# A change to a kernel

A Trainium2 kernel in raw Bass. Each change is traced through the code before it is run; then its result is given, and at the end why.

## The inputs

From the reference program:

~~~python
kernel_name = 'mk_gnn_resnorm_d4_gnn_r8_89de73'
~~~

The reference program's inputs, by name, type and shape:

~~~text
x: float32 [12500, 64]
src: int32 [200000]
dst: int32 [200000]
edge_type_33: int32 [200000]
edge_weight1: float32 [200000, 1]
L0_gnn_relation_emb: float32 [32, 64]
L1_gnn_msg_W: float32 [2, 64, 129]
L1_gnn_msg_b: float32 [2, 64]
L1_gnn_gru_Wih: float32 [2, 192, 64]
L1_gnn_gru_bih: float32 [2, 192]
L1_gnn_gru_Whh: float32 [2, 192, 64]
L1_gnn_gru_bhh: float32 [2, 192]
L2_gnn_W1_l: float32 [64, 16]
L2_gnn_b1: float32 [16]
L2_gnn_W1_r: float32 [64, 16]
L2_gnn_W2_l: float32 [16, 64]
L2_gnn_b2: float32 [64]
L2_gnn_W2_r: float32 [16, 64]
L3_gnn_W1_l: float32 [128, 64]
L3_gnn_b1: float32 [128]
L3_gnn_W1_r: float32 [128, 64]
L3_gnn_W2_l: float32 [64, 128]
L3_gnn_b2: float32 [64]
L3_gnn_W2_r: float32 [64, 128]
~~~

## The kernel

This version passes the check below. Parts that the changes do not touch are left out, as marked.

~~~python
import concourse.bass as bass
from concourse import mybir
from contextlib import ExitStack
FP32 = mybir.dt.float32
BF16 = mybir.dt.bfloat16
I32 = mybir.dt.int32
I16 = mybir.dt.int16
ALU = mybir.AluOpType
ACT = mybir.ActivationFunctionType
AX = mybir.AxisListType
P = 128
D = 64
N = 12500
NB = -(-N // P)
LAST = N - (NB - 1) * P
E = 200000
EP, EC = 125, E // 125
R = 32
G = 32
QG = G // 4
GROUPS = 52
TILES = GROUPS * G
assert TILES >= E // P + NB and GROUPS % 2 == 0
ITERS = GROUPS // 2
W = D + 2
TW = 100
C_EE, C_NE, C_A, C_PP = 96, 97, 98, 99
RW = D + 2
CH = 5
HC = 40
NCH = HC // CH
GITERS = EC // HC // 2
KB = 7
NITERS = NB // KB
# ... lines 35 to 42 left out
def build(nc, a, out):
    ctx = ExitStack()
    with ctx:
        def sb(name, shape, dt=FP32):
# ... lines 47 to 53 stand in the diff
        xs = sb("xs", [P, NB, D])
        acc = sb("acc", [P, NB, W])
        tab = sb("tab", [P, NB, TW])
        rows = sb("rows", [P, 2, G, TW])
        onehot = sb("onehot", [P, 2, G, P])
        head0 = sb("head0", [P, G, TW])
        rel0 = sb("rel0", [P, G, RW])
        msg = sb("msg", [P, G, W])
# ... lines 62 to 67 left out
        degree = sb("degree", [P, NB, 2])
# ... lines 69 to 75 stand in the diff
        relT = sb("relT", [D, R])
        relblk = sb("relblk", [P, 4, RW])
# ... lines 78 to 90 left out
        flat_rows = rows[:, :, :, :].rearrange("p a b c -> p (a b c)")
        big = flat_rows[:, 0:NB * D].rearrange("p (b d) -> p b d", d=D)
        y = tab[:, :, :].rearrange("p a b -> p (a b)")[:, 0:NB * D].rearrange("p (b d) -> p b d", d=D)
# ... lines 94 to 103 stand in the diff
        start_f = flat_rows[:, 3000:3000 + CH * NB].rearrange("p (c b) -> p c b", b=NB)
        count_f = flat_rows[:, 3500:3500 + CH * NB].rearrange("p (c b) -> p c b", b=NB)
        bucket = flat_rows[:, 4000:4000 + 6 * NB].rearrange("p (k b) -> p k b", b=NB)
        bucket_i = flat_rows.bitcast(I32)[:, 4600:4600 + 2 * NB].rearrange("p (k b) -> p k b", b=NB)
# ... lines 108 to 116 stand in the diff
            at[0] += KB * width
            return v
# ... lines 119 to 145 stand in the diff
        for n in range(4):
            for m in ("blk_staged", "blk_transposed", "blk_copied", "blk_mid", "blk_mid_kept", "blk_made", "blk_act", "blk_act2", "blk_back"):
                S[m, n + 10] = sem(f"{m}_{n}")
        block = ctx.enter_context(nc.Block())
        EPB = 5
        def over(v, w):
            return v.unsqueeze(2).to_broadcast([v.shape[0], v.shape[1], w])
        def meet(eng, k):
            eng.drain().then_inc(arrived, 1)
            eng.wait_ge(arrived, EPB * k)
# ... lines 156 to 166 stand in the diff
        slot = iter(range(SLOTS))
# ... lines 168 to 171 left out
        PA, PB, MS, EW, EO, SQ, RS = (run(n) for n in (2, 2, 2, 4, 4, 2, 2))
        OM, KC, XY, DD, DC, U1, U2, U3, A1, B1 = (run(1)[:, 0, :] for _ in range(10))
# ... lines 174 to 209 stand in the diff
                             block_rows[k].rearrange("k t -> (k t)").unsqueeze(0)).then_inc(loads, 16)
                n += 1
                sp.wait_ge(loads, n * 16)
# ... lines 213 to 223 stand in the diff
                sp.dma_start(dst.rearrange("(b p) c -> p b c", p=P), srcv).then_inc(stores, 16)
                stored += 16
                sp.wait_ge(stores, stored)
            load_rowoff(0)
            sp.wait_ge(S["q_kept", 0], NITERS)
# ... lines 229 to 231 left out
            sp.wait_ge(S["q_kept", 1], NITERS)
# ... lines 233 to 267 left out
            for l in range(2):
# ... lines 269 to 273 left out
                if l == 0:
                    sp.wait_ge(S["blk_back", 12], NITERS + 1)
                    store_table(table_lin, xs[:, :, :])
                    meet(sp, BN["c0b"])
                else:
                    sp.wait_ge(S["blk_back", 13], NITERS + 1)
                    sp.dma_start(out[0:(NB - 1) * P, :].rearrange("(b p) d -> p b d", p=P), xs[:, 0:NB - 1, :]).then_inc(stores, 16)
                    sp.dma_start(out[(NB - 1) * P:N, :], xs[0:LAST, NB - 1, :]).then_inc(stores, 16)
                    stored += 32
                    sp.wait_ge(stores, stored)
# ... lines 284 to 290 stand in the diff
                    for h in range(2):
                        await_reg(pool, "pool", S["staged", k], 2 * i + (h + 1))
                        for c in range(HC):
# ... lines 294 to 308 stand in the diff
                        in_offset=bass.IndirectOffsetOnAxis(ap=pay[:, h, t, 0:1], axis=0)).then_inc(S["gathered", m][h], 16)
            def mix(m, g, h):
                hd, rl = head[h][:, :, 0:D], rel[h][:, :, 0:D]
# ... lines 312 to 318 stand in the diff
                    gather(m, 0, 0)
# ... lines 320 to 342 left out
            for l in range(2):
                run_pass(4 + 2 * l)
                meet(pool, BN[f"c{l}a"])
                run_pass(5 + 2 * l)
# ... lines 347 to 394 stand in the diff
                    nc.tensor.transpose(ps_sel[q % 2][:, j * P:j * P + P], onehot[:, h, 4 * q + j, :], ident[:, :])
                nc.tensor.transpose(ps_type[q % 2], type_hot[:, h, 4 * q:4 * q + 4, :].rearrange("p a b -> p (a b)"),
                                    ident[:, :]).then_inc(S["transposed", m], 1)
            def fetch(m, g, h, q):
                pe.load(regs, rowoff[0:1, 1, bass.ds(g * G + 4 * q, 4)])
                await_reg(pe, "pe", S["fetch_copied", m], g * QG + (q + 1))
                await_reg(pe, "pe", S["sel_copied", m], g * QG + (q + 1))
# ... lines 402 to 405 left out
                nc.tensor.matmul(ps_rel[q % 2][:, 0:4 * RW], type_t[:, q % 2, :],
# ... lines 407 to 413 stand in the diff
                    fetch(m, g, h, q - 1)
                fetch(m, g, h, QG - 1)
            def sum_group(m, g, h):
                hyp = m < 2
# ... lines 418 to 429 stand in the diff
                    with pe.Fori(0, ITERS - 1) as i:
# ... lines 431 to 436 left out
                    sum_group(m, GROUPS - 1, 1)
# ... lines 438 to 444 stand in the diff
            def gru(t):
                s = 10 + t
                def turn_blocks(step, h):
# ... lines 448 to 450 left out
                    for j in range(KB):
                        last = nc.tensor.transpose(bank[2 + j // 4][0:D + 3, (j % 4) * P:(j % 4) * P + P], st_xs[h][:, j, :], ident[:, :])
                    last.then_inc(S["blk_transposed", s], 1)
# ... lines 454 to 477 left out
            def conv(l):
                s = 12 + l
                with pe.Fori(0, NITERS) as i:
                    await_reg(pe, "pe", S["blk_staged", s], i + 1)
                    for j in range(KB):
                        last = nc.tensor.transpose(bank[j // 4][:, (j % 4) * P:(j % 4) * P + P], st_u[:, j, :], ident[:, :])
                    last.then_inc(S["blk_transposed", s], 1)
                    await_reg(pe, "pe", S["blk_copied", s], i + 1)
                    for j in range(KB):
                        last = nc.tensor.matmul(bank[2 + j // 4][:, (j % 4) * P:(j % 4) * P + P], w_c1[:, l, :], st_uT[:, j, :],
                                                start=True, stop=True)
                    last.then_inc(S["blk_mid", s], 1)
                    await_reg(pe, "pe", S["blk_mid_kept", s], i + 1)
                    for j in range(KB):
# ... lines 492 to 498 stand in the diff
            meet(pe, BN["hop0"])
# ... lines 500 to 508 left out
            for l in range(2):
# ... lines 510 to 512 left out
                run_pass(5 + 2 * l)
# ... lines 514 to 523 stand in the diff
                    nc.scalar.activation(relblk[:, :, D + 1], relblk[:, :, D], ACT.Sqrt)
                nc.scalar.activation(stat[:, 1, :], stat[:, 0, :], ACT.Sqrt).then_inc(S["norms_done", k], 1)
# ... lines 526 to 535 stand in the diff
                    meet(act, BN[f"pass{m}"])
                    return
                act.sem_inc(S["fetch_copied", m], 2)
                def steps(g, h):
                    def copy_sel(q):
                        await_reg(act, "act", S["transposed", m], g * QG + (q + 1))
                        nc.scalar.copy(sel_t[:, q % 2, :], ps_sel[q % 2][:, :])
                        nc.scalar.copy(type_t[:, q % 2, :], ps_type[q % 2]).then_inc(S["sel_copied", m], 1)
                    def copy_fetch(q):
                        await_reg(act, "act", S["fetched", m], g * QG + (q + 1))
# ... lines 546 to 657 left out
        def _(dve):
            V = nc.vector
            def tt(o, x, y_, op, last=True):
                r = V.tensor_tensor(o, x, y_, op)
                if last:
                    dve.drain()
                return r
            def ts(o, x, c1, op1, c2=None, op2=None):
                if op2 is None:
                    V.tensor_scalar(o, x, c1, None, op1)
                else:
                    V.tensor_scalar(o, x, c1, c2, op1, op2)
                dve.drain()
            def stt(o, x, c, y_, o1, o2):
                V.scalar_tensor_tensor(out=o, in0=x, scalar=c, in1=y_, op0=o1, op1=o2)
                dve.drain()
            def recip(o, x):
                V.reciprocal(o, x)
                dve.drain()
# ... lines 677 to 730 stand in the diff
                V.tensor_copy(bucket_i[:, 0, :], bucket[:, 2, :])
# ... lines 732 to 741 left out
                for c in range(1, CH):
                    tt(start_f[:, c, :], start_f[:, c - 1, :], count_f[:, c - 1, :], ALU.add)
# ... lines 744 to 791 stand in the diff
                ts(stat[:, 1, :], stat[:, 1, :], MIN_NORM, ALU.max)
                dve.drain().then_inc(S["norms_asked", k], 1)
                dve.wait_ge(S["norms_done", k], 2)
                recip(stat[:, 3, :], stat[:, 1, :])
                tt(stat[:, 4, :], stat[:, 2, :], stat[:, 3, :], ALU.mult)
                V.tensor_copy(tab[:, :, C_NE], stat[:, 1, :])
# ... lines 798 to 809 stand in the diff
                dve.drain().then_inc(S["asked", m], 1)
# ... lines 811 to 816 left out
            def messages(m, g, h, between, meanwhile):
                t_, hd, rl, hot_ = rows[:, h, :, :], head[h], rel[h], type_hot[:, h, :, :]
# ... lines 819 to 973 left out
# ... lines 974 to 1000 stand in the diff
                messages(m, 2 * i + h, h, between, meanwhile)
# ... lines 1002 to 1009 stand in the diff
                    with dve.Fori(0, ITERS - 1) as i:
# ... lines 1011 to 1014 left out
                else:
                    with dve.Fori(0, ITERS) as i:
                        for h in range(2):
# ... lines 1018 to 1024 stand in the diff
# ... lines 1025 to 1032 left out
            def layernorm(v, ask_s, done_s, done_n):
# ... lines 1034 to 1038 left out
                dve.drain().then_inc(ask_s, 1)
# ... lines 1040 to 1053 stand in the diff
            V.memset(flat_rel[:, 0:7 * P], 0.0)
            dve.drain().then_inc(cleared, 1)
# ... lines 1056 to 1161 left out
    x["iota"] = _np.tile(_np.arange(P, dtype=_np.float32), (P, 1))
# ... lines 1163 to 1173 left out
~~~

## The check

Each version is built for the chip and then run in the instruction-level simulator with its race detector on. The run must end, and the outputs must be finite and agree with the reference within bounds. A version can fail by a data race, a semaphore race, a deadlock, NaN or inf, wrong values, a read of memory that it has not written, or a refusal by the build. The simulator fills memory that was never written with NaN and refuses most reads of bytes that still belong to an earlier tile.

## Change 1, to the kernel above

~~~diff
--- before.py
+++ after.py
@@ -47,7 +47,7 @@
             return ctx.enter_context(nc.sbuf_tensor(name, shape, dt))
         def sem(name):
             return ctx.enter_context(nc.semaphore(name))
-        payload = [nc.dram_tensor(f"payload_{k}", (TILES * P, 4), I32, kind="Internal").ap() for k in ("src", "dst")]
+        payload = [nc.dram_tensor(f"payload_{k}", (TILES * P + P, 4), I32, kind="Internal").ap() for k in ("src", "dst")]
         block_rows = [nc.dram_tensor(f"block_rows_{k}", (2, TILES), I16, kind="Internal").ap() for k in ("src", "dst")]
         table_hyp = nc.dram_tensor("table_hyp", (NB * P, TW), FP32, kind="Internal").ap()
         table_lin = nc.dram_tensor("table_lin", (NB * P, D), FP32, kind="Internal").ap()
@@ -69,7 +69,6 @@
         stat = sb("stat", [P, 6, NB])
         iota = sb("iota", [P, P])
         ident = sb("ident", [P, P])
-        iota_bf = sb("iota_bf", [P, NB], BF16)
         before = sb("before", [P, P], BF16)
         notbefore = sb("notbefore", [P, P], BF16)
         ones_bf = sb("ones_bf", [P, P], BF16)
@@ -94,10 +93,11 @@
         flat_hot = onehot[:, :, :, :].rearrange("p a b c -> p (a b c)")
         hist = flat_hot.bitcast(BF16)[0:EP, 0:2 * HC * NB].rearrange("p (h c b) -> p h c b", h=2, b=NB)
         flat_tab = tab[:, :, :].rearrange("p a b -> p (a b)")
-        edges_in = flat_tab.bitcast(I32)[0:EP, 0:4 * EC].rearrange("p (k c) -> p k c", k=4)
-        stage = flat_rows.bitcast(I32)[0:EP, 0:2 * HC * 4].rearrange("p (h c k) -> p h c k", h=2, k=4)
-        keyf = flat_rows.bitcast(BF16)[0:EP, 800:800 + EC]
-        addr = flat_rows.bitcast(I32)[0:EP, 2100:2100 + 2 * HC].rearrange("p (h c) -> p h c", h=2)
+        edges_in = acc[:, :, :].rearrange("p a b -> p (a b)").bitcast(I32)[0:EP, 0:4 * EC].rearrange("p (k c) -> p k c", k=4)
+        later = flat_hot.bitcast(BF16)[0:EP, 2 * HC * NB:4 * HC * NB].rearrange("p (h c b) -> p h c b", h=2, b=NB)
+        stage = flat_rows.bitcast(I32)[:, 0:2 * HC * 4].rearrange("p (h c k) -> p h c k", h=2, k=4)
+        keyf = [flat_rows.bitcast(BF16)[0:EP, 800 + EC * k:800 + EC * k + EC] for k in range(2)]
+        addr = flat_rows.bitcast(I32)[:, 2100:2100 + 2 * HC].rearrange("p (h c) -> p h c", h=2)
         posf = flat_rows[0:EP, 2200:2200 + HC]
         posi = flat_rows.bitcast(I32)[0:EP, 2250:2250 + 4 * HC].rearrange("p (k c) -> p k c", k=4)
         picked = flat_rows[0:EP, 2500:2500 + CH * NB].rearrange("p (c b) -> p c b", b=NB)
@@ -108,9 +108,16 @@
         TPP = TILES // P
         tile_no = flat_rows[:, 4800:4800 + TPP]
         tile_blk = flat_rows[:, 4820:4820 + TPP]
-        tile_off = flat_rows.bitcast(I16)[:, 2 * 4840:2 * 4840 + 2 * TPP].rearrange("p (k t) -> p k t", k=2)
+        tile_off = [flat_rows.bitcast(I16)[:, 2 * (4840 + 20 * k):2 * (4840 + 20 * k) + 2 * TPP].rearrange("p (k t) -> p k t", k=2)
+                    for k in range(2)]
         tile_cmp = flat_rows[:, 4900:4900 + TPP * NB].rearrange("p (t b) -> p t b", b=NB)
-        fill = msg[:, :, :].rearrange("p a b -> p (a b)").bitcast(I32)[:, 0:G * 4].rearrange("p (t k) -> p t k", k=4)
+        flat_msg = msg[:, :, :].rearrange("p a b -> p (a b)")
+        fill = flat_msg.bitcast(I32)[:, 0:G * 4].rearrange("p (t k) -> p t k", k=4)
+        rel_sq = flat_msg[:, 512:512 + 4 * D].rearrange("p (a b) -> p a b", b=D)
+        early = head0[:, :, :].rearrange("p t c -> p (t c)")
+        key_early = early.bitcast(I32)[0:EP, 0:EC]
+        type_early = early.bitcast(BF16)[0:EP, 2 * EC:3 * EC]
+        none_early = early.bitcast(BF16)[0:EP, 3 * EC:4 * EC]
         hot = flat_hot
         def part(width, at=[0]):
             v = hot[:, at[0]:at[0] + KB * width].rearrange("p (b c) -> p b c", c=width)
@@ -119,27 +126,38 @@
         st_us, st_xs = [part(P), part(P)], [part(D + 3), part(D + 3)]
         st_uT, st_xT, st_hT, st_g, st_o = part(P), part(P), part(P), part(256), part(D)
         st_u = st_us[0]
+        HB = NB // 2
+        sq_early = flat_hot[:, 4000:4000 + HB * D].rearrange("p (b d) -> p b d", d=D)
+        q_in = [flat_hot[:, 4000:4000 + KB * P].rearrange("p (b c) -> p b c", c=P), st_u]
+        q_turned = [flat_hot[:, 5000:5000 + KB * P].rearrange("p (b c) -> p b c", c=P), st_uT]
         bank = [ctx.enter_context(nc.psum_tensor(f"bank{i}", [P, 512], FP32)) for i in range(8)]
         ps_sel, ps_rel, ps_head, ps_sum = bank[0:2], bank[2:4], bank[4:6], bank[6:8]
         ps_type = [b[:, 3 * P:4 * P] for b in ps_sum]
+        ps_iota = bank[2][:, 3 * P:4 * P]
+        ps_total = [bank[0], bank[3]]
+        ps_q = [(bank[4], bank[5], bank[6]), (bank[0], bank[1], bank[2])]
         tick = {k: sem(f"tick_{k}") for k in ("sp", "pool", "dve", "act", "pe")}
         arrived = sem("arrived")
         loads = sem("loads")
+        consts_here = sem("consts_here")
+        src_here = sem("src_here")
+        edges_here = sem("edges_here")
+        filled = sem("filled")
         stores = sem("stores")
         cleared = sem("cleared")
         x_again = sem("x_again")
         S = {}
         for k in range(2):
-            for n in ("hist_counted", "start_ready", "ranked", "rank_read", "staged", "hot_ready"):
+            for n in ("hist_counted", "count_hot", "start_ready", "ranked", "rank_read", "staged", "hot_ready"):
                 S[n, k] = sem(f"{n}_{k}")
             S["sent", k] = [sem(f"sent_{k}_{h}") for h in range(2)]
             for n in ("norms_asked", "norms_done", "q_staged", "q_transposed", "q_copied", "q_made", "q_kept"):
                 S[n, k] = sem(f"{n}_{k}")
+        loaded = [sem(f"loaded_{h}") for h in range(2)]
+        hot_made, rows_free, accumulated, scattered = (sem(x) for x in ("hot_made", "rows_free", "accumulated", "scattered"))
+        LOADED, HOT, FREE, ADDED, SUMMED = ITERS * 16, GROUPS, GROUPS + 2, GROUPS * QG + 2, GROUPS * QG
         for n in range(PASSES):
-            S["loaded", n] = [sem(f"loaded_{n}_{h}") for h in range(2)]
             S["gathered", n] = [sem(f"gathered_{n}_{h}") for h in range(2)]
-            for m in ("hot_made", "rows_free", "accumulated", "scattered"):
-                S[m, n] = sem(f"{m}_{n}")
             if n < 2:
                 for m in ("transposed", "sel_copied", "fetched", "fetch_copied", "asked", "answered", "coefficients", "mixed"):
                     S[m, n] = sem(f"{m}_{n}")
@@ -156,11 +174,10 @@
         def await_reg(eng, who, s, v):
             eng.wait_ge(s, v)
             eng.sem_inc(tick[who], 1)
-        pv = [p.rearrange("(g q t) k -> g q t k", q=P, t=G) for p in payload]
-        B_CONST, B_G = 1, [2, 3]
-        b_next = 4
+        pv = [p[0:TILES * P, :].rearrange("(g q t) k -> g q t k", q=P, t=G) for p in payload]
+        b_next = 1
         BN = {}
-        for name in ("x", "prep0", "pass0", "hop0", "pass1", "hop1", "tab2", "pass2", "gru0", "pass3", "gru1",
+        for name in ("prep0", "pass0", "hop0", "pass1", "hop1", "tab2", "pass2", "gru0", "pass3", "gru1",
                      "pass4", "c0a", "pass5", "c0b", "pass6", "c1a", "pass7", "c1b"):
             BN[name] = b_next
             b_next += 1
@@ -174,36 +191,29 @@
         @block.sync
         def _(sp):
             n = 0
-            for k, name in enumerate(("src", "dst", "edge_type_33")):
-                sp.dma_start(edges_in[:, k, :], a[name]).then_inc(loads, 16)
-                n += 1
-            sp.dma_start(edges_in[:, 3, :].bitcast(FP32), a["edge_weight1"]).then_inc(loads, 16)
+            sp.dma_start(edges_in[:, 0, :], a["src"]).then_inc(src_here, 16)
             for t, name in ((iota, "iota"), (ident, "ident")):
-                sp.dma_start(t[:, :], a[name]).then_inc(loads, 16)
+                sp.dma_start(t[:, :], a[name]).then_inc(consts_here, 16)
+            for k, name in ((1, "dst"), (2, "edge_type_33")):
+                sp.dma_start(edges_in[:, k, :], a[name]).then_inc(edges_here, 16)
+            sp.dma_start(edges_in[:, 3, :].bitcast(FP32), a["edge_weight1"]).then_inc(edges_here, 16)
+            sp.wait_ge(cleared, 1)
+            with sp.Fori(0, GROUPS) as g:
+                for k in range(2):
+                    sp.dma_start(pv[k][bass.ds(g, 1)].rearrange("a q t k -> (a q) t k"), fill).then_inc(filled, 16)
+            sp.wait_ge(cleared, 2)
             sp.dma_start(relT[:, :], a["relT"]).then_inc(loads, 16)
-            n += 4
-            sp.wait_ge(cleared, 1)
             for j in range(4):
                 sp.dma_start(relblk[R * j:R * j + R, j, 0:D], a["L0_gnn_relation_emb"]).then_inc(loads, 16)
-                n += 1
-            sp.dma_start(xs[:, 0:NB - 1, :], a["x"][0:(NB - 1) * P, :].rearrange("(b p) d -> p b d", p=P)).then_inc(loads, 16)
-            sp.dma_start(xs[0:LAST, NB - 1, :], a["x"][(NB - 1) * P:N, :]).then_inc(loads, 16)
-            n += 2
-            sp.wait_ge(cleared, 2)
-            with sp.Fori(0, GROUPS) as g:
-                for k in range(2):
-                    sp.dma_start(pv[k][bass.ds(g, 1)].rearrange("a q t k -> (a q) t k"), fill).then_inc(stores, 16)
-            sp.wait_ge(stores, 2 * GROUPS * 16)
-            sp.wait_ge(loads, n * 16)
-            meet(sp, B_CONST)
-            stored = 2 * GROUPS * 16
+            sp.dma_start(tab[:, 0:NB - 1, 0:D], a["x"][0:(NB - 1) * P, :].rearrange("(b p) d -> p b d", p=P)).then_inc(loads, 16)
+            sp.dma_start(tab[0:LAST, NB - 1, 0:D], a["x"][(NB - 1) * P:N, :]).then_inc(loads, 16)
+            n += 7
+            stored = 0
             for k in range(2):
                 sp.wait_ge(S["start_ready", k], 1)
-                sp.dma_start(block_rows[k].rearrange("k (p t) -> p k t", p=P), tile_off).then_inc(stores, 16)
+                sp.dma_start(block_rows[k].rearrange("k (p t) -> p k t", p=P), tile_off[k]).then_inc(stores, 16)
                 stored += 16
-                sp.wait_ge(stores, stored)
-                meet(sp, B_G[k])
-            meet(sp, BN["x"])
+            sp.wait_ge(stores, stored)
             def load_rowoff(k):
                 nonlocal n
                 sp.dma_start(rowoff[0:1, :, :].rearrange("p k t -> p (k t)"),
@@ -213,11 +223,11 @@
             def run_pass(m, k):
                 with sp.Fori(0, ITERS) as i:
                     for h in range(2):
-                        await_reg(sp, "sp", S["rows_free", m], 2 * i + (h + 1))
+                        await_reg(sp, "sp", rows_free, 2 * i + (m * FREE + h + 1))
                         sp.dma_start(pay[:, h, :, :],
-                                     pv[k][bass.ds(2 * i + h, 1)].rearrange("a q t k -> (a q) t k")).then_inc(S["loaded", m][h], 16)
-                sp.wait_ge(S["loaded", m][1], ITERS * 16)
-                sp.wait_ge(S["loaded", m][0], ITERS * 16)
+                                     pv[k][bass.ds(2 * i + h, 1)].rearrange("a q t k -> (a q) t k")).then_inc(loaded[h], 16)
+                sp.wait_ge(loaded[1], (m + 1) * LOADED)
+                sp.wait_ge(loaded[0], (m + 1) * LOADED)
                 meet(sp, BN[f"pass{m}"])
             def store_table(dst, srcv):
                 nonlocal stored
@@ -284,7 +294,7 @@
                     meet(sp, BN["c1b"])
         @block.gpsimd
         def _(pool):
-            meet(pool, B_CONST)
+            pool.wait_ge(filled, 2 * GROUPS * 16)
             for k in range(2):
                 sent = S["sent", k]
                 with pool.Fori(0, GITERS) as i:
@@ -294,15 +304,14 @@
                             pool.indirect_dma_start(
                                 out=payload[k][:, :], out_offset=bass.IndirectOffsetOnAxis(ap=addr[:, h, c:c + 1], axis=0),
                                 in_=stage[:, h, c, :], in_offset=None).then_inc(sent[h], 16)
+            for k in range(2):
                 for h in range(2):
-                    pool.wait_ge(sent[h], GITERS * HC * 16)
-                meet(pool, B_G[k])
-            meet(pool, BN["x"])
+                    pool.wait_ge(S["sent", k][h], GITERS * HC * 16)
             meet(pool, BN["prep0"])
             def gather(m, i, h):
                 table, width = (table_hyp, TW) if m < 2 else (table_lin, D)
-                await_reg(pool, "pool", S["loaded", m][h], 16 * i + 16)
-                await_reg(pool, "pool", S["rows_free", m], 2 * i + (h + 1))
+                await_reg(pool, "pool", loaded[h], 16 * i + (m * LOADED + 16))
+                await_reg(pool, "pool", rows_free, 2 * i + (m * FREE + h + 1))
                 for t in range(G):
                     pool.indirect_dma_start(
                         out=rows[:, h, t, 0:width], out_offset=None, in_=table[:, :],
@@ -312,7 +321,7 @@
                 await_reg(pool, "pool", S["coefficients", m], g + 1)
                 nc.gpsimd.tensor_tensor(rl, rl, over(EO[:, 3, :], D), ALU.mult).then_inc(S["mixed", m], 1)
                 await_reg(pool, "pool", S["mixed", m], 2 * g + 1)
-                await_reg(pool, "pool", S["rows_free", m], g + 3)
+                await_reg(pool, "pool", rows_free, g + (m * FREE + 3))
                 nc.gpsimd.tensor_tensor(hd, hd, rl, ALU.add).then_inc(S["mixed", m], 1)
             def run_pass(m):
                 if m < 2:
@@ -347,48 +356,66 @@
                 meet(pool, BN[f"c{l}b"])
         @block.tensor
         def _(pe):
-            meet(pe, B_CONST)
-            for k in range(2):
-                totals = bank[0]
-                def count(h, first):
-                    for c in range(NCH):
-                        last = nc.tensor.matmul(totals[:, 0:CH * NB], ones_bf[0:EP, :],
-                                                hist[:, h, c * CH:c * CH + CH, :].rearrange("p c b -> p (c b)"),
-                                                start=first and c == 0, stop=False, skip_group_check=True)
-                    last.then_inc(S["hist_counted", k], 1)
-                for h in range(2):
-                    pe.wait_ge(S["hot_ready", k], h + 1)
-                    count(h, h == 0)
-                with pe.Fori(0, GITERS - 1) as i:
-                    for h in range(2):
-                        await_reg(pe, "pe", S["hot_ready", k], 2 * i + (h + 3))
-                        count(h, False)
-                place = bank[1]
+            def count(k, hot_, h, first):
+                for c in range(NCH):
+                    last = nc.tensor.matmul(ps_total[k][:, 0:CH * NB], ones_bf[0:EP, :],
+                                            hot_[:, h, c * CH:c * CH + CH, :].rearrange("p c b -> p (c b)"),
+                                            start=first and c == 0, stop=False, skip_group_check=True)
+                last.then_inc(S["hist_counted", k], 1)
+            place = bank[1]
+            def place_from_start(k):
                 pe.wait_ge(S["start_ready", k], 1)
                 nc.tensor.matmul(place[0:EP, 0:CH * NB], ident[:, 0:EP], start_f.rearrange("p c b -> p (c b)"),
                                  start=True, stop=False, skip_group_check=True)
-                with pe.Fori(0, GITERS) as i:
-                    for h in range(2):
-                        await_reg(pe, "pe", S["hot_ready", k], 2 * i + (h + 1 + 2 * GITERS))
-                        for c in range(NCH):
-                            hot_c = hist[:, h, c * CH:c * CH + CH, :].rearrange("p c b -> p (c b)")
-                            nc.tensor.matmul(place[0:EP, 0:CH * NB], before[0:EP, 0:EP], hot_c,
-                                             start=False, stop=False, skip_group_check=True).then_inc(S["ranked", k], 1)
-                            await_reg(pe, "pe", S["rank_read", k], (2 * i + h) * NCH + (c + 1))
-                            nc.tensor.matmul(place[0:EP, 0:CH * NB], notbefore[0:EP, 0:EP], hot_c,
-                                             start=False, stop=False, skip_group_check=True)
-                meet(pe, B_G[k])
-            meet(pe, BN["x"])
+            def rank(k, i, h):
+                await_reg(pe, "pe", S["hot_ready", k], 2 * i + (h + 1))
+                for c in range(NCH):
+                    hot_c = hist[:, h, c * CH:c * CH + CH, :].rearrange("p c b -> p (c b)")
+                    nc.tensor.matmul(place[0:EP, 0:CH * NB], before[0:EP, 0:EP], hot_c,
+                                     start=False, stop=False, skip_group_check=True).then_inc(S["ranked", k], 1)
+                    await_reg(pe, "pe", S["rank_read", k], (2 * i + h) * NCH + (c + 1))
+                    nc.tensor.matmul(place[0:EP, 0:CH * NB], notbefore[0:EP, 0:EP], hot_c,
+                                     start=False, stop=False, skip_group_check=True)
+            def q_step(k, i):
+                one, two, made = ps_q[k]
+                await_reg(pe, "pe", S["q_staged", k], i + 1)
+                for j in range(KB):
+                    last = nc.tensor.transpose((one, two)[j // 4][0:D, (j % 4) * P:(j % 4) * P + P], q_in[k][:, j, 0:D], ident[:, :])
+                last.then_inc(S["q_transposed", k], 1)
+                await_reg(pe, "pe", S["q_copied", k], i + 1)
+                for j in range(KB):
+                    last = nc.tensor.matmul(made[:, j * R:j * R + R], q_turned[k][0:D, j, :], relT[:, :], start=True, stop=True)
+                last.then_inc(S["q_made", k], 1)
             def make_q(k):
                 with pe.Fori(0, NITERS) as i:
-                    await_reg(pe, "pe", S["q_staged", k], i + 1)
-                    for j in range(KB):
-                        last = nc.tensor.transpose(bank[j // 4][0:D, (j % 4) * P:(j % 4) * P + P], st_u[:, j, 0:D], ident[:, :])
-                    last.then_inc(S["q_transposed", k], 1)
-                    await_reg(pe, "pe", S["q_copied", k], i + 1)
-                    for j in range(KB):
-                        last = nc.tensor.matmul(bank[2][:, j * R:j * R + R], st_uT[0:D, j, :], relT[:, :], start=True, stop=True)
-                    last.then_inc(S["q_made", k], 1)
+                    q_step(k, i)
+            for h in range(2):
+                pe.wait_ge(S["count_hot", 0], h + 1)
+                count(0, hist, h, h == 0)
+            with pe.Fori(0, GITERS - 1) as i:
+                for h in range(2):
+                    await_reg(pe, "pe", S["count_hot", 0], 2 * i + (h + 3))
+                    count(0, hist, h, False)
+            place_from_start(0)
+            for h in range(2):
+                rank(0, 0, h)
+                pe.wait_ge(S["count_hot", 1], h + 1)
+                count(1, later, h, h == 0)
+            with pe.Fori(1, GITERS) as i:
+                for h in range(2):
+                    rank(0, i, h)
+                    await_reg(pe, "pe", S["count_hot", 1], 2 * i + (h + 1))
+                    count(1, later, h, False)
+            place_from_start(1)
+            for h in range(2):
+                rank(1, 0, h)
+            with pe.Fori(1, NITERS + 1) as i:
+                for h in range(2):
+                    rank(1, i, h)
+                q_step(0, i - 1)
+            with pe.Fori(NITERS + 1, GITERS) as i:
+                for h in range(2):
+                    rank(1, i, h)
             regs = [pe.alloc_register(f"head_block_{j}") for j in range(4)]
             def turn(m, g, h, q):
                 for j in range(4):
@@ -407,7 +434,7 @@
                                  relblk[:, :, :].rearrange("p a b -> p (a b)"),
                                  start=True, stop=True).then_inc(S["fetched", m], 1)
             def fetch_group(m, g, h):
-                await_reg(pe, "pe", S["hot_made", m], g + 1)
+                await_reg(pe, "pe", hot_made, g + (m * HOT + 1))
                 turn(m, g, h, 0)
                 for q in range(1, QG):
                     turn(m, g, h, q)
@@ -418,12 +445,12 @@
                 if hyp:
                     await_reg(pe, "pe", S["answered", m], 5 * g + 5)
                 for q in range(QG):
-                    await_reg(pe, "pe", S["accumulated", m], g * QG + (q + 1))
+                    await_reg(pe, "pe", accumulated, g * QG + (m * ADDED + q + 1))
                     for j in range(4):
                         t = 4 * q + j
                         mv = head[h][:, t, 0:W] if hyp else rows[:, h, t, 0:W]
                         last = nc.tensor.matmul(ps_sum[q % 2][:, j * W:j * W + W], onehot[:, h, t, :], mv, start=True, stop=True)
-                    last.then_inc(S["scattered", m], 1)
+                    last.then_inc(scattered, 1)
             def run_pass(m):
                 if m < 2:
                     fetch_group(m, 0, 0)
@@ -438,7 +465,7 @@
                 else:
                     with pe.Fori(0, ITERS) as i:
                         for h in range(2):
-                            await_reg(pe, "pe", S["hot_made", m], 2 * i + (h + 1))
+                            await_reg(pe, "pe", hot_made, 2 * i + (m * HOT + h + 1))
                             await_reg(pe, "pe", S["gathered", m][h], (i + 1) * (G * 16))
                             sum_group(m, 2 * i + h, h)
                 meet(pe, BN[f"pass{m}"])
@@ -492,7 +519,6 @@
                         last = nc.tensor.matmul(bank[4 + j // 4][:, (j % 4) * P:(j % 4) * P + P], st_hT[:, j, :], w_c2[:, l, :],
                                                 start=True, stop=True)
                     last.then_inc(S["blk_made", s], 1)
-            make_q(0)
             meet(pe, BN["prep0"])
             run_pass(0)
             make_q(1)
@@ -514,10 +540,6 @@
                 meet(pe, BN[f"c{l}b"])
         @block.scalar
         def _(act):
-            meet(act, B_CONST)
-            for k in range(2):
-                meet(act, B_G[k])
-            meet(act, BN["x"])
             def norms(k):
                 act.wait_ge(S["norms_asked", k], 1)
                 if k == 0:
@@ -526,10 +548,11 @@
                 act.wait_ge(S["norms_asked", k], 2)
                 nc.scalar.activation(stat[:, 2, :], stat[:, 1, :], ACT.Tanh).then_inc(S["norms_done", k], 1)
             def make_q(k):
+                one, two, _ = ps_q[k]
                 with act.Fori(0, NITERS) as i:
                     await_reg(act, "act", S["q_transposed", k], i + 1)
-                    nc.scalar.copy(st_uT[0:D, 0:4, :], bank[0][0:D, :].rearrange("p (b c) -> p b c", c=P))
-                    nc.scalar.copy(st_uT[0:D, 4:KB, :], bank[1][0:D, 0:(KB - 4) * P].rearrange("p (b c) -> p b c", c=P)
+                    nc.scalar.copy(q_turned[k][0:D, 0:4, :], one[0:D, :].rearrange("p (b c) -> p b c", c=P))
+                    nc.scalar.copy(q_turned[k][0:D, 4:KB, :], two[0:D, 0:(KB - 4) * P].rearrange("p (b c) -> p b c", c=P)
                                    ).then_inc(S["q_copied", k], 1)
             def run_pass(m):
                 if m >= 2:
@@ -677,54 +700,40 @@
             def rsum(o, x):
                 V.reduce_sum(o, x, axis=AX.X)
                 dve.drain()
-            for t in (relblk,):
-                V.memset(t[:], 0.0)
-            V.memset(xs[64:128, NB - 1, :], 0.0)
-            dve.drain().then_inc(cleared, 1)
             V.memset(fill[:, :, 0:1], 0)
             V.memset(fill[:, :, 1:2], -1)
             V.memset(fill[:, :, 2:3], 1)
             V.memset(fill[:, :, 3:4], 0)
             dve.drain().then_inc(cleared, 1)
+            V.memset(relblk[:], 0.0)
+            V.memset(tab[64:128, NB - 1, 0:D], 0.0)
             V.memset(ones_bf[:, :], 1.0)
-            dve.drain()
-            meet(dve, B_CONST)
-            V.tensor_copy(iota_bf[:, :], iota[:, 0:NB])
+            V.memset(stage, 0)
+            dve.drain().then_inc(cleared, 1)
+            dve.wait_ge(consts_here, 32)
+            V.tensor_copy(ps_iota, iota[:, :])
             tt(start_f.rearrange("p c b -> p (c b)")[:, 0:P], ident[:, :], iota[:, :], ALU.mult)
             rsum(stat[:, 0, 0:1], start_f.rearrange("p c b -> p (c b)")[:, 0:P])
             V.tensor_scalar(before[:, :], iota[:, :], stat[:, 0, 0:1], None, ALU.is_gt)
             V.tensor_scalar(notbefore[:, :], iota[:, :], stat[:, 0, 0:1], None, ALU.is_le)
+            V.tensor_scalar(start_f.rearrange("p c b -> p (c b)")[:, 0:2 * HC], iota[:, 0:2 * HC], 0.0, float(TILES * P), ALU.mult, ALU.add)
             V.tensor_scalar(bucket[:, 0, 0:1], stat[:, 0, 0:1], float(TPP), None, ALU.mult)
-            TY = keyf
-            V.tensor_copy(TY, edges_in[:, 2, :])
             dve.drain()
+            V.tensor_scalar(addr.rearrange("p h c -> p (h c)"), start_f.rearrange("p c b -> p (c b)")[:, 0:2 * HC], stat[:, 0, 0:1], None, ALU.add)
             V.tensor_scalar(tile_no, iota[:, 0:TPP], bucket[:, 0, 0:1], None, ALU.add)
-            ty0 = hist[:, 0, :, :].rearrange("p c b -> p (c b)")[:, 0:EC]
-            ts(ty0, TY, 0.0, ALU.is_equal)
-            stt(TY, ty0, float(R), TY, ALU.mult, ALU.add)
-            V.tensor_copy(edges_in[:, 2, :], TY)
+            dve.drain()
             V.tensor_copy(stat[:, 5, 0:TPP], tile_no)
-            dve.drain()
-            def make_hist(h, c0):
-                V.tensor_tensor(hist[:, h, :, :], over(keyf[:, bass.ds(c0, HC)], NB),
-                                iota_bf[0:EP, :].unsqueeze(1).to_broadcast([EP, HC, NB]), ALU.is_equal)
-            for k in range(2):
-                key = edges_in[:, k, :]
-                tmpi = flat_rows.bitcast(I32)[0:EP, 2500:2500 + EC]
-                V.tensor_scalar(tmpi, key, 7, None, ALU.arith_shift_right)
-                dve.drain()
-                V.tensor_copy(keyf, tmpi)
-                dve.drain()
-                for h in range(2):
-                    make_hist(h, h * HC)
-                    dve.drain().then_inc(S["hot_ready", k], 1)
-                with dve.Fori(0, GITERS - 1) as i:
-                    for h in range(2):
-                        await_reg(dve, "dve", S["hist_counted", k], 2 * i + (h + 1))
-                        make_hist(h, i * (2 * HC) + (h + 2) * HC)
-                        dve.drain().then_inc(S["hot_ready", k], 1)
+            def make_hist(k, hot_, h, c0):
+                V.tensor_tensor(hot_[:, h, :, :], over(keyf[k][:, bass.ds(c0, HC)], NB),
+                                ps_iota[0:EP, 0:NB].unsqueeze(1).to_broadcast([EP, HC, NB]), ALU.is_equal)
+            def make_key(k):
+                V.tensor_scalar(key_early, edges_in[:, k, :], 7, None, ALU.arith_shift_right)
+                dve.drain()
+                V.tensor_copy(keyf[k], key_early)
+                dve.drain()
+            def starts(k):
                 dve.wait_ge(S["hist_counted", k], 2 * GITERS)
-                V.tensor_copy(count_f.rearrange("p c b -> p (c b)"), bank[0][:, 0:CH * NB])
+                V.tensor_copy(count_f.rearrange("p c b -> p (c b)"), ps_total[k][:, 0:CH * NB])
                 dve.drain()
                 rsum(bucket[:, 1, :], count_f.rearrange("p c b -> p b c"))
                 ts(bucket[:, 2, :], bucket[:, 1, :], float(P - 1), ALU.add)
@@ -744,48 +753,73 @@
                 tt(tile_cmp, over(stat[:, 5, 0:TPP], NB), bucket[:, 4, :].unsqueeze(1).to_broadcast([P, TPP, NB]), ALU.is_ge)
                 rsum(tile_blk, tile_cmp)
                 ts(tile_blk, tile_blk, float(NB - 1), ALU.min)
-                V.tensor_scalar(tile_off[:, 0, :], tile_blk, float(W), None, ALU.mult)
-                V.tensor_scalar(tile_off[:, 1, :], tile_blk, float(TW), None, ALU.mult)
+                V.tensor_scalar(tile_off[k][:, 0, :], tile_blk, float(W), None, ALU.mult)
+                V.tensor_scalar(tile_off[k][:, 1, :], tile_blk, float(TW), None, ALU.mult)
                 dve.drain().then_inc(S["start_ready", k], 1)
-                with dve.Fori(0, GITERS) as i:
-                    for h in range(2):
-                        c0 = i * (2 * HC) + h * HC
-                        make_hist(h, c0)
-                        dve.drain().then_inc(S["hot_ready", k], 1)
-                        await_reg(dve, "dve", S["sent", k][h], i * (HC * 16))
-                        V.tensor_copy(stage[:, h, :, 0], edges_in[:, 1 - k, bass.ds(c0, HC)])
-                        V.tensor_scalar(stage[:, h, :, 1], edges_in[:, k, bass.ds(c0, HC)], P - 1, None, ALU.bitwise_and)
-                        V.tensor_copy(stage[:, h, :, 2], edges_in[:, 2, bass.ds(c0, HC)])
-                        V.tensor_copy(stage[:, h, :, 3].bitcast(FP32), edges_in[:, 3, bass.ds(c0, HC)].bitcast(FP32))
-                        dve.drain()
-                        for c in range(NCH):
-                            await_reg(dve, "dve", S["ranked", k], (2 * i + h) * NCH + (c + 1))
-                            V.tensor_tensor(picked, bank[1][0:EP, 0:CH * NB].rearrange("p (c b) -> p c b", b=NB),
-                                            hist[:, h, c * CH:c * CH + CH, :], ALU.mult).then_inc(S["rank_read", k], 1)
-                            dve.drain()
-                            rsum(posf[:, c * CH:c * CH + CH], picked)
-                        V.tensor_copy(posi[:, 0, :], posf)
-                        dve.drain()
-                        V.tensor_scalar(posi[:, 1, :], posi[:, 0, :], P - 1, 5, ALU.bitwise_and, ALU.logical_shift_left)
-                        V.tensor_scalar(posi[:, 2, :], posi[:, 0, :], 7, G - 1, ALU.arith_shift_right, ALU.bitwise_and)
-                        V.tensor_scalar(posi[:, 3, :], posi[:, 0, :], -(P * G), None, ALU.bitwise_and)
-                        dve.drain()
-                        V.tensor_tensor(posi[:, 1, :], posi[:, 1, :], posi[:, 2, :], ALU.bitwise_or)
-                        dve.drain()
-                        V.tensor_tensor(addr[:, h, :], posi[:, 1, :], posi[:, 3, :], ALU.bitwise_or)
-                        dve.drain().then_inc(S["staged", k], 1)
-                meet(dve, B_G[k])
-            tt(big[:, 0:4, :], relblk[:, :, 0:D], relblk[:, :, 0:D], ALU.mult)
-            rsum(relblk[:, :, D], big[:, 0:4, :])
-            V.tensor_copy(tab[:, :, 0:D], xs[:, :, :])
-            V.memset(msg[:, :, D:W], 1.0)
-            V.memset(rows[:, :, :, D:W], 1.0)
-            meet(dve, BN["x"])
+            def rank(k, i, h):
+                c0 = i * (2 * HC) + h * HC
+                make_hist(k, hist, h, c0)
+                dve.drain().then_inc(S["hot_ready", k], 1)
+                await_reg(dve, "dve", S["sent", k][h], i * (HC * 16))
+                V.tensor_copy(stage[0:EP, h, :, 0], edges_in[:, 1 - k, bass.ds(c0, HC)])
+                V.tensor_scalar(stage[0:EP, h, :, 1], edges_in[:, k, bass.ds(c0, HC)], P - 1, None, ALU.bitwise_and)
+                V.tensor_copy(stage[0:EP, h, :, 2], edges_in[:, 2, bass.ds(c0, HC)])
+                V.tensor_copy(stage[0:EP, h, :, 3].bitcast(FP32), edges_in[:, 3, bass.ds(c0, HC)].bitcast(FP32))
+                dve.drain()
+                for c in range(NCH):
+                    await_reg(dve, "dve", S["ranked", k], (2 * i + h) * NCH + (c + 1))
+                    V.tensor_tensor(picked, bank[1][0:EP, 0:CH * NB].rearrange("p (c b) -> p c b", b=NB),
+                                    hist[:, h, c * CH:c * CH + CH, :], ALU.mult).then_inc(S["rank_read", k], 1)
+                    dve.drain()
+                    rsum(posf[:, c * CH:c * CH + CH], picked)
+                V.tensor_copy(posi[:, 0, :], posf)
+                dve.drain()
+                V.tensor_scalar(posi[:, 1, :], posi[:, 0, :], P - 1, 5, ALU.bitwise_and, ALU.logical_shift_left)
+                V.tensor_scalar(posi[:, 2, :], posi[:, 0, :], 7, G - 1, ALU.arith_shift_right, ALU.bitwise_and)
+                V.tensor_scalar(posi[:, 3, :], posi[:, 0, :], -(P * G), None, ALU.bitwise_and)
+                dve.drain()
+                V.tensor_tensor(posi[:, 1, :], posi[:, 1, :], posi[:, 2, :], ALU.bitwise_or)
+                dve.drain()
+                V.tensor_tensor(addr[0:EP, h, :], posi[:, 1, :], posi[:, 3, :], ALU.bitwise_or)
+                dve.drain().then_inc(S["staged", k], 1)
+            dve.wait_ge(src_here, 16)
+            make_key(0)
+            for h in range(2):
+                make_hist(0, hist, h, h * HC)
+                dve.drain().then_inc(S["count_hot", 0], 1)
+            dve.wait_ge(edges_here, 48)
+            V.tensor_copy(type_early, edges_in[:, 2, :])
+            dve.drain()
+            ts(none_early, type_early, 0.0, ALU.is_equal)
+            stt(type_early, none_early, float(R), type_early, ALU.mult, ALU.add)
+            V.tensor_copy(edges_in[:, 2, :], type_early)
+            make_key(1)
+            with dve.Fori(0, GITERS - 1) as i:
+                for h in range(2):
+                    await_reg(dve, "dve", S["hist_counted", 0], 2 * i + (h + 1))
+                    make_hist(0, hist, h, i * (2 * HC) + (h + 2) * HC)
+                    dve.drain().then_inc(S["count_hot", 0], 1)
+            starts(0)
+            for h in range(2):
+                rank(0, 0, h)
+                make_hist(1, later, h, h * HC)
+                dve.drain().then_inc(S["count_hot", 1], 1)
+            with dve.Fori(1, GITERS) as i:
+                for h in range(2):
+                    rank(0, i, h)
+                    await_reg(dve, "dve", S["hist_counted", 1], 2 * i + (h - 1))
+                    make_hist(1, later, h, i * (2 * HC) + h * HC)
+                    dve.drain().then_inc(S["count_hot", 1], 1)
+            starts(1)
             def squares(v, o):
                 tt(big, v, v, ALU.mult)
                 rsum(o, big)
-            def prepare(k):
-                squares(tab[:, :, 0:D], tab[:, :, C_EE])
+            def squares_early(v, o):
+                for b in range(0, NB, HB):
+                    tt(sq_early, v[:, b:b + HB, :], v[:, b:b + HB, :], ALU.mult)
+                    rsum(o[:, b:b + HB], sq_early)
+            def prepare(k, sq):
+                sq(tab[:, :, 0:D], tab[:, :, C_EE])
                 V.tensor_copy(stat[:, 0, :], tab[:, :, C_EE])
                 dve.drain().then_inc(S["norms_asked", k], 1)
                 dve.wait_ge(S["norms_done", k], 1)
@@ -798,12 +832,29 @@
                 V.tensor_copy(tab[:, :, C_A], stat[:, 4, :])
                 tt(stat[:, 3, :], stat[:, 4, :], stat[:, 4, :], ALU.mult)
                 tt(tab[:, :, C_PP], stat[:, 3, :], stat[:, 0, :], ALU.mult)
+            def q_step(k, i):
+                V.tensor_copy(q_in[k][:, :, 0:D], tab[:, bass.ds(i * KB, KB), 0:D])
+                dve.drain().then_inc(S["q_staged", k], 1)
+                await_reg(dve, "dve", S["q_made", k], i + 1)
+                V.tensor_copy(tab[:, bass.ds(i * KB, KB), D:D + R], ps_q[k][2][:, 0:KB * R].rearrange("p (b c) -> p b c", c=R))
+                dve.drain().then_inc(S["q_kept", k], 1)
+            def make_q(k):
                 with dve.Fori(0, NITERS) as i:
-                    V.tensor_copy(st_u[:, :, 0:D], tab[:, bass.ds(i * KB, KB), 0:D])
-                    dve.drain().then_inc(S["q_staged", k], 1)
-                    await_reg(dve, "dve", S["q_made", k], i + 1)
-                    V.tensor_copy(tab[:, bass.ds(i * KB, KB), D:D + R], bank[2][:, 0:KB * R].rearrange("p (b c) -> p b c", c=R))
-                    dve.drain().then_inc(S["q_kept", k], 1)
+                    q_step(k, i)
+            for h in range(2):
+                dve.wait_ge(S["sent", 0][h], GITERS * HC * 16)
+                rank(1, 0, h)
+            dve.wait_ge(loads, 7 * 16)
+            tt(rel_sq, relblk[:, :, 0:D], relblk[:, :, 0:D], ALU.mult)
+            rsum(relblk[:, :, D], rel_sq)
+            prepare(0, squares_early)
+            with dve.Fori(1, NITERS + 1) as i:
+                for h in range(2):
+                    rank(1, i, h)
+                q_step(0, i - 1)
+            with dve.Fori(NITERS + 1, GITERS) as i:
+                for h in range(2):
+                    rank(1, i, h)
             regs = [dve.alloc_register(f"sum_block_{j}") for j in range(16)]
             flat_acc = acc[:, :, :].rearrange("p a b -> p (a b)")
             def ask(m):
@@ -974,27 +1025,27 @@
                 V.tensor_copy(hd[:, :, D + 1], pay[:, h, :, 3].bitcast(FP32))
                 level()
                 TT(hd[:, :, 0:D], hd[:, :, 0:D], t_[:, :, 0:D], ADD)
-                dve.drain().then_inc(S["rows_free", m], 1)
+                dve.drain().then_inc(rows_free, 1)
             def make_hot(m, i, h):
-                await_reg(dve, "dve", S["loaded", m][h], 16 * i + 16)
+                await_reg(dve, "dve", loaded[h], 16 * i + (m * LOADED + 16))
                 V.tensor_tensor(onehot[:, h, :, :], over(pay[:, h, :, 1], P),
                                 iota[:, :].unsqueeze(1).to_broadcast([P, G, P]), ALU.is_equal)
                 if m < 2:
                     V.tensor_tensor(type_hot[:, h, :, :], over(pay[:, h, :, 2], R),
                                     iota[:, 1:R + 1].unsqueeze(1).to_broadcast([P, G, R]), ALU.is_equal)
-                dve.drain().then_inc(S["hot_made", m], 1)
+                dve.drain().then_inc(hot_made, 1)
             def add_sums(m, g):
                 for q in range(QG):
                     if q % 4 == 0:
                         dve.load(regs, rowoff[0:1, 0, bass.ds(g * G + 4 * q, 16)])
-                    await_reg(dve, "dve", S["scattered", m], g * QG + (q + 1))
+                    await_reg(dve, "dve", scattered, g * QG + (m * SUMMED + q + 1))
                     for j in range(4):
                         b = dve.snap(regs[4 * (q % 4) + j], min_val=0, max_val=(NB - 1) * W)
                         V.tensor_tensor(flat_acc[:, bass.ds(b, W)], flat_acc[:, bass.ds(b, W)],
                                         ps_sum[q % 2][:, j * W:j * W + W], ALU.add)
                         if j < 3:
                             dve.drain()
-                    dve.drain().then_inc(S["accumulated", m], 1)
+                    dve.drain().then_inc(accumulated, 1)
             def hyp_group(m, i, h, between, meanwhile):
                 await_reg(dve, "dve", S["gathered", m][h], (i + 1) * (G * 16))
                 await_reg(dve, "dve", S["fetch_copied", m], (2 * i + h) * QG + (QG + 2))
@@ -1002,8 +1053,8 @@
             def run_pass(m):
                 V.memset(acc[:, :, :], 0.0)
                 dve.drain()
-                dve.sem_inc(S["rows_free", m], 2)
-                dve.sem_inc(S["accumulated", m], 2)
+                dve.sem_inc(rows_free, 2)
+                dve.sem_inc(accumulated, 2)
                 if m < 2:
                     make_hot(m, 0, 0)
                     hyp_group(m, 0, 0, lambda: None, lambda: make_hot(m, 0, 1))
@@ -1018,7 +1069,7 @@
                             make_hot(m, i, h)
                             await_reg(dve, "dve", S["gathered", m][h], (i + 1) * (G * 16))
                             add_sums(m, 2 * i + h)
-                            dve.sem_inc(S["rows_free", m], 1)
+                            dve.sem_inc(rows_free, 1)
                 meet(dve, BN[f"pass{m}"])
             def hop(k, n0):
                 ts(stat[:, 2, :], acc[:, :, D], 1.0, ALU.max)
@@ -1040,14 +1091,14 @@
                 dve.wait_ge(done_s, done_n)
                 recip(stat[:, 1, :], stat[:, 1, :])
                 tt(xs[:, :, :], v, over(stat[:, 1, :], D), ALU.mult)
-            prepare(0)
             meet(dve, BN["prep0"])
             run_pass(0)
             V.tensor_copy(degree[:, :, :], acc[:, :, D:W])
             hop(0, 3)
             V.tensor_copy(tab[:, :, 0:D], acc[:, :, 0:D])
             dve.drain()
-            prepare(1)
+            prepare(1, squares)
+            make_q(1)
             meet(dve, BN["hop0"])
             run_pass(1)
             V.memset(xs[64:128, NB - 1, :], 0.0)
~~~

### Trace

1. Hunks in order.
- `payload` gains P spare rows; `iota_bf` goes.
- `edges_in` moves from `tab` to `acc`; `later`, two `keyf`, and 128-partition `stage` and `addr` appear.
- Two `tile_off`; `rel_sq` in `msg`; early scratch in `head0`.
- `sq_early`, `q_in`, `q_turned` in `onehot`; PSUM names `ps_iota`, `ps_total`, `ps_q`.
- New semaphores `consts_here`, `src_here`, `edges_here`, `filled`, `count_hot`; `loaded`, `hot_made`, `rows_free`, `accumulated`, `scattered` are shared over passes with offsets.
- Early barriers go. SP loads x into `tab`; Pool scatters 128 partitions.
- PE and DVE interleave ranking of one key with counting of the next, then ranking with q steps.
- The ones memsets of `msg` and `rows` go.

2. Sizes. NB=98, EC=1600, GITERS=20, NITERS=14, TPP=13. `acc` has 98*66=6468 words per partition and `edges_in` needs 6400. `onehot` has 8192 words: `hist` 0-3920, `later` 3920-7840, `sq_early` 4000-7136, `q_in[0]` 4000-4896, `q_turned[0]` 5000-5896. `head0` has 3200: key 0-1600, type 1600-2400, none 2400-3200. `rows` has 6400: `stage` 0-320, `keyf` 400-1200 and 1200-2000, `addr` 2100-2180, `posf` 2200, `tile_off` 4840-4853 and 4860-4873, `tile_cmp` 4900-6174. `rel_sq` takes 512-768 of `msg`'s 2112, and `fill` takes 0-128. All fit, and nothing live overlaps apart from `later` with `sq_early` and the q buffers (step 7).

3. Start-up. DVE writes `fill` and raises `cleared` to 1; SP then sends 104 fills, so `filled` ends at 1664, exactly Pool's `2 * GROUPS * 16`. The second drain follows the memsets of `relblk`, of `tab[64:128, NB - 1, 0:D]` and of `stage`; SP waits `cleared` 2 before loading relblk and x, so partitions 64-83 of the last block are cleared before being loaded. `loads` counts relT, four relblk and two x: 7, matching `dve.wait_ge(loads, 7 * 16)`. `consts_here` 32 and `edges_here` 48 are full totals, which the Trainium skill (DMA: Bandwidth & Descriptors) makes the only sound sign that data landed. PE has no constants barrier now. Its first read of `ones_bf` follows `count_hot`, and of `ident` follows `start_ready`, both raised by DVE drains after `consts_here`. `relT` is first read after `q_staged`, which follows the `loads` wait. `stored` restarts at 0 because fills no longer use `stores`; two block_rows stores give 32. Closed.

4. First key's count. DVE makes halves 0 and 1, then at i waits `hist_counted` 2i+h+1 (1, 2, up to 38 at i=18, h=1). PE waits `count_hot` 1, 2, then 2i+h+3, up to 40. `starts(0)` waits 40 before copying bank 0, and PE does not touch bank 0 after that in this phase. `type_early` is drained before `ts`, and the `edges_in` type write is drained inside `make_key(1)`. Types and the key (at most 97) are exact in BF16.

5. Interleaving rank of key 0 with count of key 1. Each rank raises `hot_ready` once, and PE waits 2i+h+1: 1, 2, 21 at i=10, 40 at the end. PE then waits `count_hot[1]` 1, 2, 2i+h+1. DVE refills `later[h]` at i=1 after `hist_counted[1]` 1 and 2, in general 2i+h-1, which is the count matmul of trip i-1, same half. For `hist[h]`, the last reader is the `notbefore` matmul of the previous trip; DVE has since waited on `ranked` of the other half, a later PE matmul, and matmuls complete in program order. No cycle appears: each engine visits rank and then count in the same order. `place_from_start(1)` writes bank 1 only after PE passed the last `rank_read`. `starts(1)` rewrites `start_f` after DVE saw `ranked[0]`, which follows PE's first read of it.

6. PSUM banks. `make_hist` reads bank 2 while PE writes banks 0, 1 or 3, later 4, 5, 6. The PSUM page of the Trainium skill makes a shared bank and quadrant an error, so does DVE ever meet PE? Bank 1 alternates by `ranked` and `rank_read`; bank 3 is read after `hist_counted[1]` 40; bank 6 is read after `q_made`, and PE writes it again only after the next `q_staged` and `q_copied`. ACT reads 4 and 5 after `q_transposed`, and PE rewrites them after `q_made` and `q_staged`. `ps_iota` is an FP32 write, and `make_hist` has one PSUM input only. Every pair is ordered.

7. Ranking key 1 with q. `rank(1,0,h)` follows `sent[0][h]` at 20*40*16=12800, so stage and addr of key 0 are free; within a key, trip i waits i*640. `sq_early` overwrites `later` after 40 counts. `stat` rows of `prepare` are used by no rank. DVE and PE both run trip 0, then 1-14 with q 0-13, then 15-19. SP stores `tab` after `q_kept` 14, and the remaining ranks do not write `tab`. `edges_in` is last read by DVE before the `acc` memset of pass 0. Pool waits both keys' sends before `prep0`, so payload reads come later; SP waits 32 on `stores` before `load_rowoff(0)`. Closed.

8. Shared counters. `rows_free`: 2+52=54 per pass, FREE=54. `accumulated`: 2+416=418, ADDED=418. `scattered`: 52*8=416, SUMMED=416. `loaded[h]`: 26*16=416, LOADED=416. `hot_made`: two before the loop plus 2*25 inside should be 52, HOT=52, though the lines inside the m<2 loop are left out. Middle case m=3, g=5, q=0: PE waits `accumulated` 3*418+41. Passes are separated by `meet`, and every increment of one counter comes from one engine or one queue with the full count awaited. Closed on the printed lines.

9. Padded scatter. `start_f[0:80]` becomes 212992, and `addr` adds the partition number, so partitions 125-127 target rows 213117-213119, inside the 213120 rows. `stage` there is zero from the memset; later writes use `0:EP`. Rows are unique inside one DMA. Across DMAs, though, all forty of a half write the same three rows with no wait between, and both halves can be in flight. The Trainium skill orders no two DMAs on a queue, so this is a write-write overlap in DRAM. The bytes are always zero, and `pv` stops at `TILES * P`, so nothing reads them. Values cannot change. Whether the detector resolves addresses of an indirect destination to rows is not shown; the earlier code also kept many such scatters into one tensor in flight, with distinct rows. This remains open.

10. Removed memsets. In pass 0 the gather fills all TW=100 columns of `rows`, so ones in `D:W` were overwritten before any printed read. For m>=2 the columns hold the ones that a `V.memset(rows[:, :, :, D:W], 1.0)` after pass 1 writes, before and after the change. `msg[:, :, D:W]` has no printed reader: `sum_group` moves `head` or `rows`. Uses of `msg` inside `messages` are left out. `xs` no longer holds x early; the printed tail clears its last block after pass 1, consistent with a reload under `x_again`, itself left out.

11. Weighing. Counts, banks and barriers close. The riskiest new access is the repeated write to the three spare payload rows; it is harmless in value because `pv` uses `p[0:TILES*P, :]`, but it could be reported as a data race. The `msg` columns come second. The forecast is a pass, with that race as the main alternative.

Verdict before the run: it passes the check (chance of passing: 75 in 100).

### Result

The version failed with a data race.

~~~text
RaceCondition: Single-core race (core 0)
WRITE(payload_src) without proper synchronization with prior op WRITE(payload_src) that updates sent_0_0 to 16, but this WRITE only waited on sent_0_0 >= 0. Both are SDMA packets (numbered per (queue, engine) ring, over the whole run, in the order their producers registered them): prior is packet #0 on SWDGE queue 0 (qPoolDynamic) engine 15; current is packet #1 on SWDGE queue 0 (qPoolDynamic) engine 15: same ring (engine 15), but no packet from #0 up to (not including) #1 carries DMB or WB, and a bit on the later packet itself orders nothing before it. Remedy: DMB or WB on the earlier packet  [cut]
Prior Instruction I-443 :  PL DMACopy out=[dt.int32@payload_src_set:[[4, 213120], [1, 4]]] in=[dt.int32@rows_set:[[6400, 128], [1, 4]], dt.int32@rows_set+2100:[[6400, 128], [1, 1]], R[Pool_last_index_441]] queue=qPoolDynamic mode=Copy oob_is_err=True cce_op=AluOpType.bypass single_packet=False ant_dge_precooked=False  update:S[sent_0_0]+=16
Current Instruction I-446 :  PL DMACopy out=[dt.int32@payload_src_set:[[4, 213120], [1, 4]]] in=[dt.int32@rows_set+4:[[6400, 128], [1, 4]], dt.int32@rows_set+2101:[[6400, 128], [1, 1]], R[Pool_last_index_444]] queue=qPoolDynamic mode=Copy oob_is_err=True cce_op=AluOpType.bypass single_packet=False ant_dge_precooked=False  update:S[sent_0_0]+=16
~~~

## Trying a fix

Step 9 found it: I-443 (column 2100) and I-446 (2101) both write payload_src rows 213117-213119, unordered. Columns need separate spare rows; trips are already ordered by sent. The same missing ordering lets load_rowoff(0) raise loads during DVE's 112 wait; SP must first await its seven loads.

~~~diff
--- before.py
+++ after.py
@@ -48,5 +48,5 @@
         def sem(name):
             return ctx.enter_context(nc.semaphore(name))
-        payload = [nc.dram_tensor(f"payload_{k}", (TILES * P + P, 4), I32, kind="Internal").ap() for k in ("src", "dst")]
+        payload = [nc.dram_tensor(f"payload_{k}", (TILES * P + P + 2 * HC * (P - EP), 4), I32, kind="Internal").ap() for k in ("src", "dst")]
         block_rows = [nc.dram_tensor(f"block_rows_{k}", (2, TILES), I16, kind="Internal").ap() for k in ("src", "dst")]
         table_hyp = nc.dram_tensor("table_hyp", (NB * P, TW), FP32, kind="Internal").ap()
@@ -215,4 +215,5 @@
                 stored += 16
             sp.wait_ge(stores, stored)
+            sp.wait_ge(loads, n * 16)
             def load_rowoff(k):
                 nonlocal n
@@ -717,5 +718,5 @@
             V.tensor_scalar(before[:, :], iota[:, :], stat[:, 0, 0:1], None, ALU.is_gt)
             V.tensor_scalar(notbefore[:, :], iota[:, :], stat[:, 0, 0:1], None, ALU.is_le)
-            V.tensor_scalar(start_f.rearrange("p c b -> p (c b)")[:, 0:2 * HC], iota[:, 0:2 * HC], 0.0, float(TILES * P), ALU.mult, ALU.add)
+            V.tensor_scalar(start_f.rearrange("p c b -> p (c b)")[:, 0:2 * HC], iota[:, 0:2 * HC], float(P - EP), float(TILES * P), ALU.mult, ALU.add)
             V.tensor_scalar(bucket[:, 0, 0:1], stat[:, 0, 0:1], float(TPP), None, ALU.mult)
             dve.drain()
~~~

Column c of 80 now sends its padding to rows 212992 + 3c + 125 through 127, ending at 213356 inside 213360 rows, so no two columns meet. A half reuses its rows only after sent counts its whole previous trip. The added wait asks for 7 * 16 on loads, which depend on nothing later. The remaining risk is a fault in the heavily interleaved ranking or in left-out lines that the early stop hid. Chance of passing: 77 in 100.

The patched version passed the check.

The run confirms that the patched version passes the check; it was not run on a chip. For the check, distinct spare rows cure the fault and keep the 128-partition scatter, at 240 more rows per payload. The `loads` wait was not tested alone. It makes `load_rowoff(0)` wait for the earlier loads. "SP must first await its seven loads" is too strong: a separate semaphore for the `rowoff` load would serve too. "Columns need separate spare rows" is too strong as well: scattering only the first 125 partitions, as before the change, would also avoid the shared rows.

## Why change 1 failed

The deciding rule is in the message and agrees with the Trainium skill's page DMA: Bandwidth & Descriptors: packets on one ring are not ordered in their writes without a barrier or a wait on the earlier DMA's completion semaphore. Before the change, 125 partitions with distinct rows protected the same loop, which had no wait between its scatters either.

A chip's result would not be harmed: the shared rows receive only zeros, and `pv` never reads them.

On a chip. Only the checker objects to this; by the code and the pages no harm to the result on a chip follows (not run).

The trace in hindsight. Step 9 left the overlap open because it was "not shown" whether the detector resolves indirect rows. Step 11 let harmless values outweigh it, although the check fails any data race, whatever bytes are written. The earlier kernel was evidence: it passed with many unordered scatters into the one `payload` tensor, so the detector did not treat an indirect output as the whole tensor. Rows written twice were the new thing, and the patched version, still with unwaited scatters but distinct rows, passes.

Step 3 is also wrong to close `loads`. SP's increment from `load_rowoff(0)` was ordered neither after DVE's `dve.wait_ge(loads, 7 * 16)` nor after the seven increments which that wait counts, so it could meet part of the count. So "Counts, banks and barriers close" in step 11 is too wide. The patched version orders the increment after those seven. Whether the checker would report it without that wait is not run.

To carry over. When a scatter is padded to more partitions with fixed dummy addresses, check whether successive unwaited scatters write the same dummy rows: same-queue order does not order their writes, and a race check can fail even when the bytes are identical and never read.
